# A change to a kernel

A Trainium2 kernel in raw Bass. Each change is traced through the code before it is run; then its result is given, and at the end why.

## The inputs

From the reference program:

~~~python
kernel_name = 'mk_xattn_ffn_d1_seqx_r8_828e6c'
~~~

The reference program's inputs, by name, type and shape:

~~~text
x: float32 [64, 128, 128]
ctx_768: float32 [64, 77, 96]
L0_xattn_q_w: float32 [128, 128]
L0_xattn_q_b: float32 [128]
L0_xattn_kv_w: float32 [96, 256]
L0_xattn_kv_b: float32 [256]
L0_xattn_proj_w: float32 [128, 128]
L0_xattn_proj_b: float32 [128]
L0_ffn_gamma: float32 [128]
L0_ffn_beta: float32 [128]
L0_ffn_router_w: float32 [8, 128]
L0_ffn_W1: float32 [8, 128, 512]
L0_ffn_W2: float32 [8, 512, 128]
~~~

## The kernel

This version passes the check below. Parts that the changes do not touch are left out, as marked.

~~~python
from contextlib import ExitStack
import concourse.bass as bass
from concourse import mybir
F = mybir.dt.float32
R = mybir.dt.float32r
U32 = mybir.dt.uint32
ALU = mybir.AluOpType
ACT = mybir.ActivationFunctionType
AX = mybir.AxisListType
NB, S, D = 64, 128, 128
CS, CD = 77, 96
H, HD = 16, 8
E, FF = 8, 512
BLK = 512
NBLK = (2 * NB * S + E * (BLK - 1)) // BLK
AREA = NB * S + BLK
K1 = 18
# ... lines 18 to 31 stand in the diff
    def __getitem__(self, name):
        if name not in self.made:
            self.made[name] = self.ctx.enter_context(self.nc.semaphore("s_" + name))
        return self.made[name]
class Waiter:
    def __init__(self, eng, sems):
        self.eng, self.sems, self.met = eng, sems, {}
    def wait_ge(self, name, value):
        if value > self.met.get(name, 0):
            self.met[name] = value
            self.eng.wait_ge(self.sems[name], value)
# ... lines 43 to 59 stand in the diff
        return (at(c, "RT") + gap(3) + at(c, "LT") + gap(1) + at(c, "LS") + gap(2) + at(c, "LE") + gap(3)
                + [("TP", c, k) for k in range(13)] + gap(1) + at(c, "RK") + gap(2) + [("TP", c, k) for k in range(13, 17)])
    def rows(c):
        out = []
        for j in range(8):
            out += [("SW", c, j)] + gap(5 if c < NC - 4 else 2)
        return out
    def table(k):
        return ([("TA", k, j) for j in range(13)] + gap(3) + [("TM", k), ("TE", k)] + [("TA", k, j) for j in range(13, 18) if k == 1])
    def counted(c):
        i = COUNTED.index(c)
        return ([("PD",)] if c == NC - 1 else []) + [("TN", i, j) for j in range(3)] + {NC - 4: table(1), NC - 1: table(2)}.get(c, [])
    tails = [[], [], [], []]
    out, blocks = [], False
    scatters = []
    def put(step):
        if step:
            out.append(step)
            if step[:1] == ("TP",) and step[2] == 16:
                if blocks:
                    scatters.extend(("SW", step[1], j) for j in range(8))
                else:
                    tails[2] += gap(3) + rows(step[1])
            if step[:1] == ("TP",) and step[2] == 13 and step[1] in COUNTED:
                tails[3] += counted(step[1])
# ... lines 85 to 124 stand in the diff
    blocks = True
    scatters += [step for step in tails[2] if step]
    tails[2] = []
    results = []
    for step in expert_steps():
# ... lines 130 to 135 left out
        if step[0] == "M1":
            late = step[1] >= 10 and step[2] == 3
            for _ in range(2 if late else 1):
                if scatters:
                    put(scatters.pop(0))
                elif results and step[1] >= 2 + results[0][1]:
                    put(results.pop(0))
        if step[0] == "YT" and step[1] == NBLK - 1:
            for step in results:
# ... lines 145 to 151 stand in the diff
        late = late or step[0] == "BT"
        if step[0] in BANKED:
            k = 2 if late else n % 3
            uses[step] = (k, taken[k])
# ... lines 156 to 161 stand in the diff
def expert_steps():
    out = [("BX", 0), ("BW1", 0), ("BW2", 0), ("BX", 1), ("BW1", 1), ("BW2", 1), ("BX", 2), ("BW1", 2), ("BW2", 2), ("BT", 0)]
# ... lines 164 to 201 left out
def xattn_moe(nc, x, ctx_in, qw, qb, kw, kb, vw, vb, pw, pb, gam, bet, rwT, W1, W2, ident, sel, one24, iota, cst, tok, spare, out):
    st = ExitStack()
    with st:
        sems = Sems(nc, st)
        def tile(ctx, name, shape, dt=F, n=1):
            ts = [ctx.enter_context(nc.sbuf_tensor(f"{name}_{i}" if n > 1 else name, shape, dt)) for i in range(n)]
            return ts[0] if n == 1 else ts
# ... lines 209 to 222 left out
        idf = tile(st, "idf", [128, 128])
# ... lines 224 to 228 left out
        xh = tile(st, "xh", [128, 4, 128], F, 2)
        xTf = tile(st, "xTf", [128, TC])
        x1 = tile(st, "x1", [128, 4, 128], F, 3)
# ... lines 232 to 235 left out
        rs = tile(st, "rs", [128, 3, 4], F, 2)
        ve = tile(st, "ve", [128, 3, 4], F, 2)
        ng = tile(st, "ng", [128, 2, 4], F, 2)
# ... lines 239 to 255 left out
        near, mid = tile(st, "near", [128, 8]), tile(st, "mid", [128, 8])
# ... lines 257 to 274 left out
        sa = ExitStack()
        qwf = tile(sa, "qwf", [128, 128])
        kwf = tile(sa, "kwf", [CD, 128])
        vwf = tile(sa, "vwf", [CD, 128])
# ... lines 279 to 302 stand in the diff
        cum = cum1, tile(sb, "cum2", [128, 24, 24])
        xnb = tile(sb, "xnb", [128, TC], F, 2)
        gh, gl = tile(sb, "gh", [128, TC], R, 2), tile(sb, "gl", [128, TC], R, 2)
        sf = tile(sb, "sf", [128, TC], F, 3)
        sh = tile(sb, "sh", [128, TC], R, 6)
        sl = tile(sb, "sl", [128, TC], R, 6)
        w1 = [ws[:, 0:2, :]] + [t[:, :, :] for t in tile(sb, "w1o", [128, 2, 512], R, 2)]
# ... lines 310 to 315 left out
        rr = tile(sb, "rr", [128, NC, TC])
# ... lines 317 to 323 stand in the diff
            n += step[0] == "SC"
            m += step[0] == "M1"
            scored[step], layered[step] = n, m
# ... lines 327 to 333 stand in the diff
        rows_res = res.rearrange("b n d -> (b n) d")
        def bank(*step):
            s, n = uses[step]
            return pm[s], f"pm{s}", n
        def freed(*step):
            s, n = uses[step]
            return f"pm{s}", n + 1
        qc_done = lambda c, g: freed("QG", c, g)
# ... lines 342 to 344 left out
        def _(eng):
            w = Waiter(eng, sems)
# ... lines 347 to 358 stand in the diff
                    w.wait_ge("cT", c - 2)
# ... lines 360 to 364 left out
            def XT(c):
# ... lines 366 to 368 left out
            def KD(p):
# ... lines 370 to 372 left out
                w.wait_ge("c_kd", s + 1)
# ... lines 374 to 397 stand in the diff
            def WL(e_):
# ... lines 399 to 402 left out
            def WS(e_, k):
# ... lines 404 to 415 left out
            def BX(u):
                if u not in at_row:
                    w.wait_ge("tab", 1 if u < K1 else 2)
                    top = min(u + 4, K1 if u < K1 else NBLK)
                    at_row.update(zip(range(u, top), many(offi, u, top, E * AREA + (E - 2) * BLK)))
                    at_exp.update(zip(range(u, top), many(ebi, u, top, E - 1)))
                    for s in range(2):
                        w.wait_ge(f"sw{s}", 128 * ((NC - 2 - s) // 2 if u < K1 else NC // 2))
# ... lines 424 to 430 stand in the diff
            def BW1(u):
                w.wait_ge("wst", 16 * E)
# ... lines 433 to 445 stand in the diff
                k = c % 4
                w.wait_ge(f"so{k}", 16 * (c // 4))
                last = K1 + 7 if c < 8 else K1 + 12 if c < 12 else NBLK - 1
                for s in range(NYO):
                    w.wait_ge(f"ys{s}", 64 * ((last - s) // NYO + 1))
                load(y0[k][:, :], lines(ys[0:NB * S], c), f"cb{k}")
                load(y1[k][:, :], lines(ys[NB * S:2 * NB * S], c), f"cb{k}")
# ... lines 453 to 460 left out
            for dst, src in ((vwf[:, :], vw), (pwf[:, :], pw), (vbb[:, :], vb), (pbb[:, :], pb), (cols[:, 2:3], gam),
# ... lines 462 to 464 left out
                load(dst, src, "ld_v")
# ... lines 466 to 472 stand in the diff
            for k in range(4):
                w.wait_ge(f"so{k}", 16 * (NC // 4))
        @block.tensor
        def _(eng):
            w = Waiter(eng, sems)
            def three(dst, wh, wl, xh_, xl, name):
                eng.matmul(dst, wl, xh_, start=True, stop=False)
                eng.matmul(dst, wh, xh_, start=False, stop=False)
                eng.matmul(dst, wh, xl, start=False, stop=True).then_inc(sems[name], 1)
# ... lines 482 to 515 left out
                eng.matmul(t[:, :], selr[:, 4 + g, :], ql[:, :], start=False, stop=True).then_inc(sems["qc"], 1)
# ... lines 517 to 522 left out
                eng.matmul(t[:, 0:KC], selr[:, 12 + g, :], kl[:, :], start=False, stop=True).then_inc(sems["kc"], 1)
            def VP(c):
                w.wait_ge("ld_v", N_LDV)
                w.wait_ge(*freed("CT", c))
                t, s, n = bank("VP", c)
                w.wait_ge(s, n)
                for i in range(4):
# ... lines 530 to 581 stand in the diff
                w.wait_ge(s, n)
                for i in range(4):
                    ins = eng.transpose(t[:, i * 128:(i + 1) * 128], zz[c % 2][:, i, 0:128], idf[:, :])
                ins.then_inc(sems["zT"], 1)
            def RT(c):
# ... lines 587 to 611 left out
            def BT(u):
# ... lines 613 to 616 left out
                for q in range(4):
                    ins = eng.transpose(pm[1][:, q * 128:(q + 1) * 128], xb[u % 3][:, q, 0:128], idf[:, :])
                ins.then_inc(sems["bT"], 1)
            def M1(u, f):
                k = 4 * u + f
                w.wait_ge(f"w1{u % 3}", 16 * (u // 3 + 1))
# ... lines 623 to 636 stand in the diff
                fs = slice(f * 128, (f + 1) * 128)
                eng.matmul(t[:, :], w2[u % 3][:, 1, fs], sh[k % 6][:, :], start=(f == 0), stop=False)
                eng.matmul(t[:, :], w2[u % 3][:, 0, fs], sh[k % 6][:, :], start=False, stop=False)
                eng.matmul(t[:, :], w2[u % 3][:, 0, fs], sl[k % 6][:, :], start=False, stop=(f == 3)).then_inc(sems["M2"], 1)
# ... lines 641 to 658 left out
        def _(eng):
# ... lines 660 to 692 left out
            def QG(c, g):
                if g % 2 == 0:
                    return
# ... lines 696 to 737 stand in the diff
                w.wait_ge("ld_v", N_LDV)
                w.wait_ge("rt", c - 1)
                eng.activation(xn[c % 2][:, :], t[:, :], ACT.Identity, bias=cols[:, 3:4],
                               scale=cols[:, 2:3]).then_inc(sems[s], 1)
            def LE(c):
                w.wait_ge(*freed("RT", c))
                eng.activation(sm[c % 2][:, 1, :, :], sm[c % 2][:, 0, :, :], ACT.Exp, scale=1.0 / TEMP).then_inc(sems["r2"], 1)
            def WS(e_, k):
                s = e_ % 2
                w.wait_ge(f"wr{s}", 32 * (e_ // 2 + 1))
# ... lines 748 to 754 stand in the diff
            def M1(u, f):
                k = 4 * u + f
# ... lines 757 to 765 stand in the diff
                w.wait_ge("yT", u)
                w.wait_ge("M2", 4 * u + 4)
                w.wait_ge("yX", u - 1)
                eng.copy(yT[u % 2][:, :], (pm[0], po)[u % 2][:, :]).then_inc(sems["yT"], 1)
# ... lines 770 to 777 stand in the diff
        @block.vector
        def _(eng):
            w = Waiter(eng, sems)
            def stats(c, k, src, *i4):
                if c >= 1:
                    w.wait_ge(f"mv{k}", 4 * c)
                for i in i4:
                    eng.bn_stats(bst[:, k, i, :], src[:, i, :]).then_inc(sems[f"bst{k}"], 1)
            def aggr(c, k):
                w.wait_ge(f"bst{k}", 4 * c + 4)
                if c >= 2:
                    w.wait_ge(f"rs{k}", c - 1)
                    w.wait_ge(f"nm_{k}", c - 1)
# ... lines 791 to 800 stand in the diff
                t, s, _ = bank("QP", c)
                w.wait_ge("qh", c + 1)
                w.wait_ge("qc", 4 * c)
                eng.scalar_tensor_tensor(ql[:, :], t[:, :], cols[:, 0:1], qh[:, :].bitcast(F), ALU.add, ALU.subtract).then_inc(sems[s], 1)
            def KL(c):
                t, s, _ = bank("KP", c)
# ... lines 807 to 809 left out
            def QG(c, g):
                if g % 2:
                    return
# ... lines 813 to 821 stand in the diff
                w.wait_ge("v", c + 1)
# ... lines 823 to 863 stand in the diff
# ... lines 864 to 873 left out
                eng.tensor_reduce(s4[c % 2][:, 0, :], logits(c), AX.X, ALU.max).then_inc(sems["router"], 1)
# ... lines 875 to 877 left out
                                  ALU.subtract).then_inc(sems[bank("RT", c)[1]], 1)
# ... lines 879 to 883 left out
                    eng.tensor_reduce(r[:, 1, :], p[:, 1, :, :], AX.X, ALU.add).then_inc(sems["router"], 1)
                elif k == 1:
                    ready(c, "r3")
                    eng.reciprocal(r[:, 2, :], r[:, 1, :]).then_inc(sems["router"], 1)
# ... lines 888 to 890 left out
                                      ALU.mult).then_inc(sems["router"], 1)
# ... lines 892 to 894 left out
                        eng.max(m8[b][:, i, :], p[:, 2, i, :]).then_inc(sems["router"], 1)
# ... lines 896 to 898 left out
                        eng.max_index(i8[b][:, i, :], m8[b][:, i, :], p[:, 2, i, :]).then_inc(sems["router"], 1)
                elif k == 7:
                    ready(c, "r7")
                    eng.tensor_copy(if8[b][:, :, :], i8[b][:, :, :]).then_inc(sems["router"], 1)
# ... lines 903 to 907 left out
                                      ALU.is_equal).then_inc(sems["router"], 1)
# ... lines 909 to 911 left out
                    eng.tensor_tensor(msk[:, 2:6, :], oh[b][:, 0, :, :], oh[b][:, 1, :, :], ALU.add).then_inc(sems["router"], 1)
# ... lines 913 to 918 left out
                    eng.tensor_tensor(msum[:, 2:6, :], msk[:, 2:6, :], msk[:, 1:5, :], ALU.add).then_inc(sems["router"], 1)
# ... lines 920 to 922 left out
                                             ALU.add).then_inc(sems["router"], 1)
# ... lines 924 to 929 left out
                    eng.tensor_scalar(tokf[(c + 1) % 2][:, :], tokf[b][:, :], float(TC), None, ALU.add).then_inc(sems["router"], 1)
# ... lines 931 to 946 left out
                                      ALU.mult).then_inc(sems["router"], 1)
# ... lines 948 to 950 left out
                                      ALU.add).then_inc(sems["router"], 1)
# ... lines 952 to 972 left out
            def TA(k, j):
# ... lines 974 to 976 left out
                step = lambda ins: ins.then_inc(sems["ta"], 1)
# ... lines 978 to 984 stand in the diff
                        step(eng.tensor_scalar(line[1][:, 1:2], p512[:, :], float(K1 * BLK), None, ALU.add))
# ... lines 986 to 1026 left out
            def TE(k):
                t, s, _ = bank("TM", k)
# ... lines 1029 to 1032 left out
                eng.tensor_copy(ebi[:, lo:hi], v[:, :, 1]).then_inc(sems["tab"], 1)
# ... lines 1034 to 1040 stand in the diff
                eng.tensor_tensor(w8[:, :, :, :], xb[u % 3][:, :, 128:144].rearrange("p q (a e) -> p q a e", a=2),
                                  tab[:, u, 2:10].unsqueeze(1).unsqueeze(1).to_broadcast([128, 4, 2, 8]), ALU.mult).then_inc(sems["w8"], 1)
                w.wait_ge("xnb", u + 1)
                w.wait_ge("M1", 4 * (u - 1))
                eng.tensor_copy(gh[s][:, :], xnb[s][:, :]).then_inc(sems["gh"], 1)
                w.wait_ge("gh", u + 1)
                eng.tensor_tensor(gl[s][:, :], xnb[s][:, :], gh[s][:, :].bitcast(F), ALU.subtract).then_inc(sems["gl"], 1)
# ... lines 1048 to 1076 left out
            def YA(c):
# ... lines 1078 to 1081 left out
                w.wait_ge("rr", 16 * NC)
                eng.tensor_tensor(y0[k][:, :], y1[k][:, :], rr[:, c, :], ALU.add).then_inc(sems["yr"], 1)
# ... lines 1084 to 1090 stand in the diff
            eng.memset(msum[:, 0:2, :], 0.0).then_inc(sems["c_v"], 1)
            eng.memset(mcum[:, 0, :], 0.0).then_inc(sems["c_v"], 1)
            for i in range(2):
                eng.memset(past[i][:, 0:1], 1.0).then_inc(sems["c_v"], 1)
                eng.memset(upto[i][:, 0:1], 0.0).then_inc(sems["c_v"], 1)
            eng.memset(past[1][:, 25:26], 0.0).then_inc(sems["c_v"], 1)
            eng.memset(span[0][:, 0:8], 0.0).then_inc(sems["c_v"], 1)
# ... lines 1098 to 1106 left out
        def _(eng):
# ... lines 1108 to 1114 stand in the diff
                                      ALU.mult).then_inc(sems[name], 1)
            def A2(c):
# ... lines 1117 to 1120 left out
                eng.tensor_scalar(ng[b][:, 0, :], mv[b][:, 0, :, 0], -1.0, None, ALU.mult).then_inc(sems["nm_0"], 1)
                w.wait_ge("ve0", c + 1)
                eng.tensor_tensor(rs[b][:, 0, :], ve[b][:, 0, :], nhalf[:, 0, :], ALU.pow).then_inc(sems["rs0"], 1)
# ... lines 1124 to 1137 stand in the diff
                w.wait_ge("zz", 4 * (c - 1))
                w.wait_ge("xr", 4 * (c - 1))
                eng.tensor_scalar(ve[b][:, 1, :], mv[b][:, 1, :, 1], EPS, None, ALU.add).then_inc(sems["ve1"], 1)
# ... lines 1141 to 1217 left out
def kernel(**inputs):
# ... lines 1219 to 1238 left out
    for name, a in args:
        a = np.ascontiguousarray(a)
        arrays[f"in_{name}"] = a
        aps.append(nc.dram_tensor(f"in_{name}", a.shape, mybir.dt.from_np(a.dtype), kind="ExternalInput").ap())
# ... lines 1243 to 1246 left out
~~~

## The check

Each version is built for the chip and then run in the instruction-level simulator with its race detector on. The run must end, and the outputs must be finite and agree with the reference within bounds. A version can fail by a data race, a semaphore race, a deadlock, NaN or inf, wrong values, a read of memory that it has not written, or a refusal by the build. The simulator fills memory that was never written with NaN and refuses most reads of bytes that still belong to an earlier tile.

## Change 1, to the kernel above

~~~diff
--- before.py
+++ after.py
@@ -18,14 +18,15 @@
 NYO = 8
 ROW = 144
 NC = NB // 4
+NP = NB // 2
 TC = 4 * S
 KC = 4 * CS
 SCALE = float(HD) ** -0.5
 EPS = 1e-5
 TEMP = 1.5
-N_LDW, N_LDV, N_CV = 6 * 16, 13 * 16, 15
+N_LDW, N_LDV, N_CV = 6 * 16, 13 * 16, 21
 ONE_EPS, EPS_EPS = 1.0 + EPS, EPS * EPS
-SLOTS = "SC0 Pv2 ST0 ON SC1 Pv3 ST1 MT SC2 ST2 PR Pu0 OT SC3 ST3 Pu1"
+SLOTS = "ST0 EX00 SC00 EX01 SC01 PV SC02 SC03 OE ON ST1 EX10 SC10 EX11 SC11 OT SC12 SC13 MT PR ND"
 class Sems:
     def __init__(self, nc, ctx):
         self.nc, self.ctx, self.made = nc, ctx, {}
@@ -43,17 +44,16 @@
 def stage_order():
     at = lambda c, *names: [(n, c) for n in names] if 0 <= c < NC else []
     gap = lambda n: [None] * n
-    def front(c0, i):
-        c, n = c0 + 1, c0 + 2
-        if i == 0:
-            return at(c, "CT", "XT", "XP") + [None]
-        if i == 1:
-            return at(c, "KP") + [None] + at(c, "KL", "QP") + [None] + at(c, "QL") + at(n, "LX") + [None]
-        if i == 2:
-            two = [("KG", c, 0), ("KG", c, 1), ("KG", c, 2), ("KG", c, 3), ("QG", c, 0), ("QG", c, 1)]
-            return (two if 0 <= c < NC else []) + at(n, "A0", "A1", "A2")
-        two = [("QG", c, 2), ("QG", c, 3)]
-        return (two if 0 <= c < NC else []) + at(c, "VP") + at(n, "XH")
+    def front(s):
+        k, odd = divmod(s, 2)
+        if odd:
+            c = k + 1
+            kg = [("KG", c, g) for g in range(4)] + [("KD", 2 * c)] if 0 <= c < NC else []
+            qg = [("QG", c, g) for g in range(4)] if 0 <= c < NC else []
+            return at(k + 2, "XH") + kg + at(k + 2, "XP") + qg
+        c = k + 1
+        return (([("KD", 2 * k + 1)] if 0 <= k < NC else []) + at(c, "CT", "XT") + gap(1) + at(c, "KP") + gap(1) + at(c, "KL", "QP") + gap(1) + at(c, "QL")
+                + at(k, "VP") + at(k + 2, "A0", "A1", "A2") + at(k + 3, "LX"))
     def norms(c):
         return at(c, "B0", "B1", "B2") + gap(22) + at(c, "B3", "XR") + gap(12) + at(c, "ZT", "XS") + gap(4)
     def router(c):
@@ -85,40 +85,36 @@
     def go():
         for steps in tails:
             put(steps.pop(0) if steps else None)
-    ok = lambda b: 0 <= b < NB
-    for t in range(-8, NB + 4):
-        c0, i = divmod(t, 4)
-        if i == 1 and 0 <= c0 - 2 < NC:
-            tails[0] += norms(c0 - 2)
-        if i == 1 and 0 <= c0 - 3 < NC:
-            tails[1] += router(c0 - 3)
-        if t >= 4 and t % 6 == 4 and t // 6 < E:
-            put(("WL", t // 6))
-        if t >= 5 and t % 6 in (5, 0) and (t - 5) // 6 < E:
-            put(("WS", (t - 5) // 6, 0 if t % 6 == 5 else 1))
-        near = front(c0, i)
+    ok = lambda p: 0 <= p < NP
+    for s in range(-6, NP + 4):
+        k, odd = divmod(s, 2)
+        if odd and 0 <= k - 2 < NC:
+            tails[0] += norms(k - 2)
+        if odd and 0 <= k - 4 < NC:
+            tails[1] += router(k - 4)
+        if s >= 2 and s % 3 == 2 and s // 3 < E:
+            put(("WL", s // 3))
+        if s >= 4 and s % 3 in (1, 2) and (s - 4) // 3 < E:
+            put(("WS", (s - 4) // 3, s % 3 - 1))
         steps = []
-        if t % 2 == 1 and ok(t + 1):
-            put(("KD", (t + 1) // 2))
-        if t % 2 == 0 and ok(t):
-            steps.append(("QD", t // 2))
-        of = {"SC": ("SC", t), "ST": ("ST", t - 2), "Pv": ("PV", t - 3), "Pu": ("PV", t - 2), "ON": ("ON", t - 4),
-              "MT": ("MT", t - 1), "PR": ("PR", t - 4), "OT": ("OT", t - 3)}
-        for s in SLOTS.split():
-            name, b = of[s[:2]]
-            if ok(b):
-                steps.append((name, b, int(s[2:])) if s[2:] else (name, b))
+        for name in SLOTS.split():
+            p = s - {"ST": 1, "EX": 1, "SC": 0, "PV": 2, "OE": 2, "OT": 2, "ON": 3, "PR": 3, "MT": 0, "ND": 0}[name[:2]]
+            if ok(p):
+                steps.append((name[:2], p, *(int(d) for d in name[2:])))
+        near = front(s)
         n = max(len(steps), 1)
         fed = 0
         for k in range(n):
             if k < len(steps):
                 put(steps[k])
+                go()
             while near and fed < len(near) * (k + 1) // n:
                 put(near[fed])
+                go()
                 fed += 1
-            go()
         for step in near[fed:]:
             put(step)
+            go()
     tails[1] += gap(max(len(tails[0]) - len(tails[1]), 0) + 3) + router(NC - 2)
     tails[0] += norms(NC - 1)
     tails[1] += gap(max(len(tails[0]) - len(tails[1]), 0) + 5) + router(NC - 1)
@@ -145,7 +141,7 @@
                 put(step)
     return out
 COUNTED = (7, 11, 12, 15)
-BANKED = ("XT", "QP", "CT", "KP", "QG", "KG", "VP", "MT", "OT", "ON", "PR", "ZT", "RT", "RK", "TM")
+BANKED = ("SC", "XT", "QP", "CT", "KP", "QG", "KG", "VP", "MT", "OT", "ON", "PR", "ZT", "RT", "RK", "TM")
 def bank_uses(order):
     uses, taken, n, late = {}, [0, 0, 0], 0, False
     for step in order:
@@ -156,6 +152,7 @@
             taken[k] += 1
             n += 1
     return uses, taken
+NX = 6
 LAG = 3
 SHARED = 10
 FIRST_SUM = 29
@@ -279,24 +276,23 @@
         pwf = tile(sa, "pwf", [128, 128])
         vbb = tile(sa, "vbb", [CS, 128])
         pbb = tile(sa, "pbb", [128, 128])
-        xin = tile(sa, "xin", [128, 4, 128], F, 4)
+        xin = tile(sa, "xin", [128, 4, 128], F, NX)
         cin = tile(sa, "cin", [CS, 4, CD], F, 3)
         cf = tile(sa, "cf", [CD, KC], F, 2)
         qh, ql = tile(sa, "qs", [128, TC], R, 2)
         kh, kl = tile(sa, "ks", [128, KC], R, 2)
         qc = tile(sa, "qc", [128, 4, 4, S], R, 2)
         kc = tile(sa, "kc", [128, 4, 4, CS], R, 2)
-        qd = tile(sa, "qd", [128, 2, 4, 4, S], R, 2)
         kd = tile(sa, "kd", [128, 2, 4, 4, CS], R, 2)
-        v9 = tile(sa, "v9", [CS, 4 * H, 9], F, 2)
-        P = tile(sa, "P", [CS, 4 * S], F, 4)
-        mx = tile(sa, "mx", [128, 16], F, 2)
-        nm = tile(sa, "nm", [16, 128], R, 2)
+        v18 = tile(sa, "v18", [CS, 2, 2, H, 18], F, 2)
+        P = tile(sa, "P", [CS, 4, 4, S], F, 4)
+        mx = tile(sa, "mx", [128, 32], F, 2)
+        nm = tile(sa, "nm", [32, 128], R, 2)
         osb = tile(sa, "osb", [128, 4, 128], F, 2)
-        rd = tile(sa, "rd", [128, 16], F, 2)
-        on = tile(sa, "on", [128, 128], F, 2)
+        rd = tile(sa, "rd", [128, 2, H], F, 2)
+        on = tile(sa, "on", [128, 2, 128], F, 2)
         wr = tile(sa, "wr", [128, 2, 512], F, 2)
-        oT = tile(sa, "oT", [128, 128], F, 2)
+        oT = tile(sa, "oT", [128, 2, 128], F, 2)
         sa.close()
         sb = ExitStack()
         xb = [xb0] + tile(sb, "xb", [128, 4, ROW], F, 2)
@@ -317,7 +313,8 @@
         y0, y1 = tile(sb, "y0", [128, TC], F, 4), tile(sb, "y1", [128, TC], F, 4)
         sb.close()
         pt = lambda name, n: [st.enter_context(nc.psum_tensor(f"{name}{i}", [128, 512], F)) for i in range(n)]
-        pm, ps, pT, po = pt("pm", 3), pt("ps", 2), pt("pt", 2), pt("po", 1)[0]
+        pm, po = pt("pm", 3), pt("po", 1)[0]
+        pT = st.enter_context(nc.psum_tensor("pt", [128, 4, 512], F))
         order = stage_order()
         scored, layered, n, m = {}, {}, 0, 0
         for step in order:
@@ -327,7 +324,7 @@
         uses, taken_a = bank_uses(order)
         before = bank_uses(order[:order.index(("BT", 0))])[1]
         flat = lambda t: t[:, :, :].rearrange("p a b -> p (a b)")
-        hid = ps + pT
+        hid = [pT[:, k, :] for k in range(4)]
         W2v = W2.rearrange("e (k p) d -> e p k d", p=128)
         lines = lambda a, c: a[TC * c:TC * (c + 1), :].rearrange("(p q) d -> p (q d)", p=128)
         rows_out = out.rearrange("b n d -> (b n) d")
@@ -347,12 +344,12 @@
             def load(dst, src, name):
                 eng.dma_start(dst, src).then_inc(sems[name], 16)
             def x_load(c):
-                load(xin[c % 4][:, :, :], x[4 * c:4 * c + 4].rearrange("b n d -> n b d"), f"lx{c % 4}")
+                load(xin[c % NX][:, :, :], x[4 * c:4 * c + 4].rearrange("b n d -> n b d"), f"lx{c % NX}")
             def c_load(c):
                 load(cin[c % 3][:, :, :], ctx_in[4 * c:4 * c + 4].rearrange("b m d -> m b d"), f"lc{c % 3}")
             def LX(c):
-                if c >= 4:
-                    w.wait_ge(*freed("PR", 4 * (c - 4) + 3))
+                if c >= NX:
+                    w.wait_ge(*freed("PR", 2 * (c - NX) + 1))
                 if c >= 1:
                     x_load(c)
                 if c >= 3:
@@ -374,24 +371,8 @@
                 if p >= 2:
                     w.wait_ge("S", 8 * (p - 1))
                 for j in range(4):
-                    load(kd[s][32 * j:32 * j + 32, :, :, j, :].rearrange("p i g m -> p (i g) m").bitcast(F),
-                         kc[c % 2][32 * j:32 * j + 32, i:i + 2, :, :].rearrange("p i g m -> p (i g) m").bitcast(F), f"kd{s}")
-            def QD(p):
-                c, i, s = p // 2, 2 * (p % 2), p % 2
-                for g in range(4):
-                    w.wait_ge(*qc_done(c, g))
-                w.wait_ge("c_qd", s + 1)
-                if p >= 2:
-                    w.wait_ge("T", 8 * (p - 1))
-                for j in range(4):
-                    load(qd[s][32 * j:32 * j + 32, :, :, j, :].rearrange("p i g m -> p (i g) m").bitcast(F),
-                         qc[c % 2][32 * j:32 * j + 32, i:i + 2, :, :].rearrange("p i g m -> p (i g) m").bitcast(F), f"qd{s}")
-            def MT(b):
-                p = b // 2
-                w.wait_ge(*freed("MT", b))
-                w.wait_ge(f"qd{p % 2}", 64 * (p // 2 + 1))
-                load(qd[p % 2][24:25, b % 2, :, :, :].rearrange("p g j n -> p (g j) n").bitcast(F), nm[b % 2][:, :].bitcast(F),
-                     f"nm{b % 2}")
+                    load(kd[s][32 * j:32 * j + 24, :, :, j, :].rearrange("p i g m -> p (i g) m").bitcast(F),
+                         kc[c % 2][32 * j:32 * j + 24, i:i + 2, :, :].rearrange("p i g m -> p (i g) m").bitcast(F), f"kd{s}")
             def XS(c):
                 w.wait_ge("xr", 4 * c + 4)
                 load(res[4 * c:4 * c + 4].rearrange("b n d -> n b d"), xr[c % 2][:, :, :], f"sx{c % 2}")
@@ -424,7 +405,7 @@
                     if u >= K1:
                         w.wait_ge("pads", 16 * (E + 1))
                 if u == 1:
-                    w.wait_ge(*freed("PR", NB - 1))
+                    w.wait_ge(*freed("PR", NP - 1))
                 w.wait_ge("bT", u - 2)
                 w.wait_ge("w8", u - 2)
                 load(flat(xb[u % 3]), xs[bass.ds(at_row[u], BLK), :].rearrange("(p q) w -> p (q w)", p=128), f"xb{u % 3}")
@@ -433,13 +414,13 @@
                 w.wait_ge("wlo", 2 * E)
                 w.wait_ge("M1", 4 * (u - 2))
                 if u == 1:
-                    w.wait_ge(*freed("PR", NB - 1))
+                    w.wait_ge(*freed("PR", NP - 1))
                 load(w1[u % 3].bitcast(F), wsd[bass.ds(at_exp[u], 1), 0:2].rearrange("e a p w -> p (e a) w"), f"w1{u % 3}")
             def BW2(u):
                 w.wait_ge("M2", 4 * (u - 2))
                 load(w2[u % 3].bitcast(F), wsd[bass.ds(at_exp[u], 1), 2:4].rearrange("e a p w -> p (e a) w"), f"w2{u % 3}")
             def RL(c):
-                w.wait_ge(*freed("PR", NB - 1))
+                w.wait_ge(*freed("PR", NP - 1))
                 w.wait_ge(f"sx{c % 2}", 16 * (c // 2 + 1))
                 load(rr[:, c, :], lines(rows_res, c), "rr")
             def YL(c):
@@ -466,7 +447,7 @@
             load(tokf[0][:, :], tok, "ld_t")
             load(xs[E * AREA:, :].rearrange("(p q) w -> p (q w)", q=4), spare[BLK:, :].rearrange("(p q) w -> p (q w)", q=4), "pads")
             w.wait_ge("ld_t", 16)
-            stages = {"LX": LX, "XT": XT, "KD": KD, "QD": QD, "MT": MT, "XS": XS, "WL": WL, "WS": WS, "PD": PD, "BX": BX, "BW1": BW1, "BW2": BW2, "RL": RL, "YL": YL}
+            stages = {"LX": LX, "XT": XT, "KD": KD, "XS": XS, "WL": WL, "WS": WS, "PD": PD, "BX": BX, "BW1": BW1, "BW2": BW2, "RL": RL, "YL": YL}
             for name, *at in order:
                 if name in stages:
                     stages[name](*at)
@@ -530,52 +511,62 @@
                     ins = eng.matmul(t[0:CS, i * 128:(i + 1) * 128], cf[c % 2][:, i * CS:(i + 1) * CS], vwf[:, :],
                                      start=True, stop=True)
                 ins.then_inc(sems["v"], 1)
-            def SC(b, g):
-                c, i, p, k = b // 4, b % 4, b // 2, 4 * b + g
+            def SC(p, i, g):
+                c, n_ = p // 2, 2 * (p % 2) + i
                 w.wait_ge(*qc_done(c, g))
                 w.wait_ge(f"kd{p % 2}", 64 * (p // 2 + 1))
-                w.wait_ge("mx", k - 1)
-                eng.matmul(ps[k % 2][:, 0:KC], qc[c % 2][:, i, g, :], kd[p % 2][:, b % 2, g, :, :], start=True,
+                t, s, n = bank("SC", p, i, g)
+                w.wait_ge(s, n)
+                eng.matmul(t[:, 0:KC], qc[c % 2][:, n_, g, :], kd[p % 2][:, i, g, :, :], start=True,
                            stop=True).then_inc(sems["S"], 1)
-            def MT(b):
-                w.wait_ge("mx", 4 * b + 4)
-                t, s, n = bank("MT", b)
-                w.wait_ge(s, n)
-                eng.transpose(t[0:16, 0:128], mx[b % 2][:, :], idf[:, :]).then_inc(sems["mT"], 1)
-            def ST(b, g):
-                c, i, p, k = b // 4, b % 4, b // 2, 4 * b + g
-                w.wait_ge(f"nm{b % 2}", 16 * (b // 2 + 1))
-                w.wait_ge("p", k - 1)
-                eng.matmul(pT[k % 2][0:CS, :], kc[c % 2][:, i, g, :], qd[p % 2][:, b % 2, g, :, :], start=True,
-                           stop=True).then_inc(sems["T"], 1)
-            def PV(b, g):
-                c, i, k = b // 4, b % 4, 4 * b + g
+            def MT(p):
+                w.wait_ge(*freed("SC", p, 1, 3))
+                t, s, n = bank("MT", p)
+                w.wait_ge(s, n)
+                eng.transpose(t[0:32, 0:128], mx[p % 2][:, :], idf[:, :]).then_inc(sems["mT"], 1)
+            def ST(p, i):
+                c, n_ = p // 2, 2 * (p % 2) + i
+                w.wait_ge(f"nm{p % 2}", 64 * (p // 2 + 1))
+                w.wait_ge("p", 2 * (2 * p + i))
+                for g in range(4):
+                    for j in range(4):
+                        at_j = slice(32 * j, 32 * j + 32)
+                        ins = eng.matmul(pT[0:CS, j, g * S:(g + 1) * S], kc[c % 2][at_j, n_, g, :], qc[c % 2][at_j, n_, g, :],
+                                         start=True, stop=True)
+                ins.then_inc(sems["T"], 1)
+            def PV(p):
+                c = p // 2
                 w.wait_ge(*freed("VP", c))
                 w.wait_ge("c_v", N_CV)
-                w.wait_ge("p", k + 1)
-                if g == 0:
-                    w.wait_ge("osb", b)
-                for j in range(4):
-                    ins = eng.matmul(po[32 * j:32 * j + 9, g * 128:(g + 1) * 128], v9[c % 2][:, i * H + 4 * g + j, :],
-                                     P[k % 4][:, j * S:(j + 1) * S], start=True, stop=True)
+                w.wait_ge("p", 4 * p + 4)
+                w.wait_ge("osb", p)
+                for g in range(4):
+                    for i in range(2):
+                        for j in range(4):
+                            ins = eng.matmul(po[32 * j:32 * j + 18, g * 128:(g + 1) * 128], v18[c % 2][:, p % 2, i, 4 * g + j, :],
+                                             P[(2 * p + i) % 4][:, j, g, :], start=(i == 0), stop=(i == 1))
                 ins.then_inc(sems["Og"], 1)
-            def OT(b):
-                w.wait_ge("osb", b + 1)
-                t, s, n = bank("OT", b)
+            def OT(p):
+                w.wait_ge("osb", p + 1)
+                t, s, n = bank("OT", p)
                 w.wait_ge(s, n)
                 for g in range(4):
-                    ins = eng.transpose(t[:, g * 128:(g + 1) * 128], osb[b % 2][:, g, :], idf[:, :])
+                    ins = eng.transpose(t[:, g * 128:(g + 1) * 128], osb[p % 2][:, g, :], idf[:, :])
                 ins.then_inc(sems["oX"], 1)
-            def ON(b):
-                w.wait_ge(*freed("OT", b))
-                t, s, n = bank("ON", b)
-                w.wait_ge(s, n)
-                eng.transpose(t[:, 0:128], on[b % 2][:, :], idf[:, :]).then_inc(sems["onT"], 1)
-            def PR(b):
-                w.wait_ge(*freed("ON", b))
-                t, s, n = bank("PR", b)
-                w.wait_ge(s, n)
-                eng.matmul(t[:, 0:128], oT[b % 2][:, :], pwf[:, :], start=True, stop=True).then_inc(sems["pr"], 1)
+            def ON(p):
+                w.wait_ge(*freed("OT", p))
+                t, s, n = bank("ON", p)
+                w.wait_ge(s, n)
+                for i in range(2):
+                    ins = eng.transpose(t[:, i * 128:(i + 1) * 128], on[p % 2][:, i, :], idf[:, :])
+                ins.then_inc(sems["onT"], 1)
+            def PR(p):
+                w.wait_ge(*freed("ON", p))
+                t, s, n = bank("PR", p)
+                w.wait_ge(s, n)
+                for i in range(2):
+                    ins = eng.matmul(t[:, i * 128:(i + 1) * 128], oT[p % 2][:, i, :], pwf[:, :], start=True, stop=True)
+                ins.then_inc(sems["pr"], 1)
             def ZT(c):
                 w.wait_ge("zz", 4 * c + 4)
                 t, s, n = bank("ZT", c)
@@ -623,14 +614,14 @@
                 w.wait_ge("gl", u + 1)
                 w.wait_ge("sh", k - 3)
                 fs = slice(f * 128, (f + 1) * 128)
-                three(hid[k % 4][:, :], w1[u % 3][:, 0, fs], w1[u % 3][:, 1, fs], gh[u % 2][:, :], gl[u % 2][:, :], "M1")
+                three(hid[k % 4], w1[u % 3][:, 0, fs], w1[u % 3][:, 1, fs], gh[u % 2][:, :], gl[u % 2][:, :], "M1")
             def M2(u, f):
                 k = 4 * u + f
                 w.wait_ge(f"w2{u % 3}", 16 * (u // 3 + 1))
                 w.wait_ge("sl", k + 1)
                 if k == 0:
                     w.wait_ge("pm0", before[0])
-                    w.wait_ge("osb", NB)
+                    w.wait_ge("osb", NP)
                 if f == 0:
                     w.wait_ge("yT", u - 1)
                 t = (pm[0], po)[u % 2]
@@ -696,42 +687,43 @@
                 t, s, _ = bank("QG", c, g)
                 w.wait_ge("qc", 4 * c + g + 1)
                 if c >= 2:
-                    w.wait_ge("S", 16 * (c - 1))
-                    for p in (2 * c - 4, 2 * c - 3):
-                        w.wait_ge(f"qd{p % 2}", 64 * (p // 2 + 1))
+                    w.wait_ge("T", 4 * (c - 1))
                 eng.copy(qc[c % 2][:, :, g, :], t[:, :].rearrange("p (i n) -> p i n", i=4)).then_inc(sems[s], 1)
             def KG(c, g):
                 t, s, _ = bank("KG", c, g)
                 w.wait_ge("kc", 4 * c + g + 1)
                 if c >= 2:
-                    w.wait_ge("T", 16 * (c - 1))
-                    for p in (2 * c - 4, 2 * c - 3):
-                        w.wait_ge(f"kd{p % 2}", 64 * (p // 2 + 1))
+                    w.wait_ge("T", 4 * (c - 1))
                 eng.activation(kc[c % 2][:, :, g, :], t[:, 0:KC].rearrange("p (i n) -> p i n", i=4), ACT.Identity,
                                bias=cols[:, 4:5]).then_inc(sems[s], 1)
-            def MT(b):
-                t, s, _ = bank("MT", b)
-                w.wait_ge("mT", b + 1)
-                if b >= 2:
-                    w.wait_ge(f"nm{b % 2}", 16 * (b // 2))
-                eng.copy(nm[b % 2][:, :], t[0:16, 0:128]).then_inc(sems[s], 1)
-            def ST(b, g):
-                k = 4 * b + g
-                w.wait_ge("T", k + 1)
-                w.wait_ge("Og", k - 3)
-                eng.activation(P[k % 4][:, :], pT[k % 2][0:CS, :], ACT.Exp, scale=SCALE).then_inc(sems["p"], 1)
-            def PV(b, g):
-                if g < 3:
-                    return
-                w.wait_ge("Og", 4 * b + 4)
-                w.wait_ge("oX", b - 1)
+            def MT(p):
+                t, s, _ = bank("MT", p)
+                w.wait_ge("mT", p + 1)
+                if p >= 2:
+                    w.wait_ge(f"nm{p % 2}", 64 * (p // 2))
+                eng.copy(nm[p % 2][:, :], t[0:32, 0:128]).then_inc(sems[s], 1)
+            def ND(p):
+                c, i = p // 2, 2 * (p % 2)
+                w.wait_ge(*freed("MT", p))
+                for j in range(4):
+                    eng.dma_start(qc[c % 2][32 * j + 24:32 * j + 25, i:i + 2, :, :].rearrange("p i g n -> p (i g) n").bitcast(F),
+                                  nm[p % 2][8 * j:8 * j + 8, :].bitcast(F)).then_inc(sems[f"nm{p % 2}"], 16)
+            def EX(p, i, h):
+                w.wait_ge("T", 2 * p + i + 1)
+                w.wait_ge("Og", p - 1)
+                two = slice(2 * h, 2 * h + 2)
+                eng.activation(P[(2 * p + i) % 4][:, two, :, :], pT[0:CS, two, :].rearrange("m j (g n) -> m j g n", g=4), ACT.Exp,
+                               scale=SCALE).then_inc(sems["p"], 1)
+            def OE(p):
+                w.wait_ge("Og", p + 1)
+                w.wait_ge("oX", p - 1)
                 w.wait_ge("c_v", N_CV)
-                eng.copy(osb[b % 2][:, :, :], po[:, :]).then_inc(sems["osb"], 1)
-            def ON(b):
-                t, s, _ = bank("ON", b)
-                w.wait_ge("onT", b + 1)
-                w.wait_ge("pr", b - 1)
-                eng.copy(oT[b % 2][:, :], t[:, 0:128]).then_inc(sems[s], 1)
+                eng.copy(osb[p % 2][:, :, :], po[:, :]).then_inc(sems["osb"], 1)
+            def ON(p):
+                t, s, _ = bank("ON", p)
+                w.wait_ge("onT", p + 1)
+                w.wait_ge("pr", p - 1)
+                eng.copy(oT[p % 2][:, :, :], t[:, 0:256].rearrange("p (i d) -> p i d", i=2)).then_inc(sems[s], 1)
             def ZT(c):
                 t, s, _ = bank("ZT", c)
                 w.wait_ge("zT", c + 1)
@@ -748,7 +740,7 @@
                 w.wait_ge("wst", 16 * e_)
                 eng.copy(ws[:, 2 * k, :], wr[s][:, k, :]).then_inc(sems["whi"], 1)
             def BT(u):
-                w.wait_ge(*freed("PR", NB - 1))
+                w.wait_ge(*freed("PR", NP - 1))
                 w.wait_ge("bT", u + 1)
                 w.wait_ge("gl", u - 1)
                 eng.activation(xnb[u % 2][:, :], pm[1][:, :], ACT.Identity, bias=cols[:, 3:4], scale=cols[:, 2:3]).then_inc(sems["xnb"], 1)
@@ -757,9 +749,9 @@
                 t = hid[k % 4]
                 w.wait_ge("M1", k + 1)
                 w.wait_ge("sl", k - 2)
-                eng.activation(sf[k % 3][:, :], t[:, :], ACT.Silu).then_inc(sems["sf"], 1)
+                eng.activation(sf[k % 3][:, :], t, ACT.Silu).then_inc(sems["sf"], 1)
                 w.wait_ge("M2", k - 5)
-                eng.activation(sh[k % 6][:, :], t[:, :], ACT.Silu).then_inc(sems["sh"], 1)
+                eng.activation(sh[k % 6][:, :], t, ACT.Silu).then_inc(sems["sh"], 1)
             def YC(u):
                 if SHARED <= u < FIRST_SUM:
                     return
@@ -770,8 +762,8 @@
             def YS(c):
                 w.wait_ge("yr", c + 1)
                 eng.dma_start(lines(rows_out, c), y0[c % 4][:, :]).then_inc(sems[f"so{c % 4}"], 16)
-            stages = {"XT": XT, "QP": QP, "CT": CT, "KP": KP, "QG": QG, "KG": KG, "MT": MT, "ST": ST, "PV": PV, "ON": ON, "ZT": ZT,
-                      "LE": LE, "WS": WS, "BT": BT, "M1": M1, "YC": YC, "YS": YS}
+            stages = {"XT": XT, "QP": QP, "CT": CT, "KP": KP, "QG": QG, "KG": KG, "MT": MT, "ND": ND, "EX": EX, "OE": OE, "ON": ON,
+                      "ZT": ZT, "LE": LE, "WS": WS, "BT": BT, "M1": M1, "YC": YC, "YS": YS}
             for name, *at in order:
                 if name in stages:
                     stages[name](*at)
@@ -791,10 +783,10 @@
                 for i in range(4):
                     eng.bn_aggr(mv[c % 2][:, k, i, :], bst[:, k, i, :]).then_inc(sems[f"mv{k}"], 1)
             def A0(c):
-                w.wait_ge(f"lx{c % 4}", 16 * (c // 4 + 1))
-                stats(c, 0, xin[c % 4], 0, 1)
+                w.wait_ge(f"lx{c % NX}", 16 * (c // NX + 1))
+                stats(c, 0, xin[c % NX], 0, 1)
             def A1(c):
-                stats(c, 0, xin[c % 4], 2, 3)
+                stats(c, 0, xin[c % NX], 2, 3)
             def A2(c):
                 aggr(c, 0)
             def QL(c):
@@ -813,9 +805,7 @@
                 t, s, _ = bank("QG", c, g)
                 w.wait_ge("qc", 4 * c + g + 1)
                 if c >= 2:
-                    w.wait_ge("S", 16 * (c - 1))
-                    for p in (2 * c - 4, 2 * c - 3):
-                        w.wait_ge(f"qd{p % 2}", 64 * (p // 2 + 1))
+                    w.wait_ge("T", 4 * (c - 1))
                 eng.tensor_copy(qc[c % 2][:, :, g, :], t[:, :].rearrange("p (i n) -> p i n", i=4)).then_inc(sems[s], 1)
             def VP(c):
                 t, s, _ = bank("VP", c)
@@ -823,41 +813,40 @@
                 w.wait_ge("ld_v", N_LDV)
                 w.wait_ge("c_v", N_CV)
                 if c >= 2:
-                    w.wait_ge("Og", 16 * (c - 1))
-                for i in range(4):
-                    ins = eng.tensor_tensor(v9[c % 2][:, i * H:(i + 1) * H, 0:8],
-                                            t[0:CS, i * 128:(i + 1) * 128].rearrange("p (h d) -> p h d", h=H),
-                                            vbb[:, :].rearrange("p (h d) -> p h d", h=H), ALU.add)
-                    if i == 3:
-                        ins.then_inc(sems[s], 1)
-            def SC(b, g):
-                k = 4 * b + g
-                w.wait_ge("S", k + 1)
-                w.wait_ge("mT", b - 1)
-                eng.tensor_reduce(mx[b % 2][:, 4 * g:4 * g + 4], ps[k % 2][:, 0:KC].rearrange("p (j m) -> p j m", j=4),
-                                  AX.X, ALU.max, negate=True).then_inc(sems["mx"], 1)
-            def OT(b):
-                t, s, _ = bank("OT", b)
-                v = t[:, :].rearrange("p (h r) -> p h r", r=32)
-                w.wait_ge("oX", b + 1)
-                if b >= 2:
-                    w.wait_ge(*freed("OT", b - 2))
-                eng.reciprocal(rd[b % 2][:, :], v[:, :, 8]).then_inc(sems["rd"], 1)
-                w.wait_ge("rd", b + 1)
-                w.wait_ge("onT", b - 1)
-                eng.tensor_tensor(on[b % 2][:, :].rearrange("p (h d) -> p h d", d=8), v[:, :, 0:8],
-                                  rd[b % 2][:, :].unsqueeze(2).to_broadcast([128, 16, 8]), ALU.mult).then_inc(sems[s], 1)
-            def PR(b):
-                c, i = b // 4, b % 4
-                t, s, _ = bank("PR", b)
-                w.wait_ge("pr", b + 1)
+                    w.wait_ge("Og", 2 * (c - 1))
+                v = t[0:CS, :].rearrange("p (u i h d) -> p u i h d", u=2, i=2, h=H)
+                b = vbb[:, :].rearrange("p (h d) -> p h d", h=H).unsqueeze(1).to_broadcast([CS, 2, H, 8])
+                eng.tensor_tensor(v18[c % 2][:, :, 0, :, 0:8], v[:, :, 0, :, :], b, ALU.add)
+                eng.tensor_tensor(v18[c % 2][:, :, 1, :, 9:17], v[:, :, 1, :, :], b, ALU.add).then_inc(sems[s], 1)
+            def SC(p, i, g):
+                t, s, _ = bank("SC", p, i, g)
+                w.wait_ge("S", 8 * p + 4 * i + g + 1)
+                w.wait_ge("mT", p - 1)
+                eng.tensor_reduce(mx[p % 2][:, 4 * i + g:32:8], t[:, 0:KC].rearrange("p (j m) -> p j m", j=4),
+                                  AX.X, ALU.max, negate=True).then_inc(sems[s], 1)
+            def OT(p):
+                t, s, _ = bank("OT", p)
+                v = t[:, :].rearrange("p (h r) -> p h r", r=32)[:, :, 0:18].rearrange("p h (i r) -> p i h r", i=2)
+                w.wait_ge("oX", p + 1)
+                if p >= 2:
+                    w.wait_ge(*freed("OT", p - 2))
+                eng.reciprocal(rd[p % 2][:, :, :], v[:, :, :, 8]).then_inc(sems["rd"], 1)
+                w.wait_ge("rd", p + 1)
+                w.wait_ge("onT", p - 1)
+                eng.tensor_tensor(on[p % 2][:, :, :].rearrange("p i (h d) -> p i h d", d=8), v[:, :, :, 0:8],
+                                  rd[p % 2][:, :, :].unsqueeze(3).to_broadcast([128, 2, H, 8]), ALU.mult).then_inc(sems[s], 1)
+            def PR(p):
+                c, i = p // 2, 2 * (p % 2)
+                t, s, _ = bank("PR", p)
+                w.wait_ge("pr", p + 1)
                 w.wait_ge("xp", 4 * c + 4)
                 if c >= 3:
                     w.wait_ge("xr", 4 * (c - 2))
-                eng.tensor_tensor(x1[c % 3][:, i, :], t[:, 0:128], xin[c % 4][:, i, :], ALU.add).then_inc(sems[s], 1)
+                eng.tensor_tensor(x1[c % 3][:, i:i + 2, :], t[:, 0:256].rearrange("p (i d) -> p i d", i=2), xin[c % NX][:, i:i + 2, :],
+                                  ALU.add).then_inc(sems[s], 1)
             def B0(c):
-                for b in range(4 * c, 4 * c + 4):
-                    w.wait_ge(*freed("PR", b))
+                for p in (2 * c, 2 * c + 1):
+                    w.wait_ge(*freed("PR", p))
                 stats(c, 1, x1[c % 3], 0, 1)
             def B1(c):
                 stats(c, 1, x1[c % 3], 2, 3)
@@ -978,7 +967,7 @@
                 if j == 0:
                     w.wait_ge("tn", 9 if k == 1 else 12)
                     if k == 2:
-                        w.wait_ge(*freed("PR", NB - 1))
+                        w.wait_ge(*freed("PR", NP - 1))
                     if k == 1:
                         step(eng.tensor_tensor(span[0][:, 8:16], near[:, :], span[0][:, 16:24], ALU.min))
                     else:
@@ -1034,7 +1023,7 @@
                 eng.tensor_copy(tab[:, lo:hi, :], v).then_inc(sems[s], 1)
             def BT(u):
                 s = u % 2
-                w.wait_ge(*freed("PR", NB - 1))
+                w.wait_ge(*freed("PR", NP - 1))
                 w.wait_ge(f"xb{u % 3}", 16 * (u // 3 + 1))
                 w.wait_ge(*freed("TM", 1 if u < K1 else 2))
                 w.wait_ge("w4", u)
@@ -1084,7 +1073,10 @@
             eng.memset(po[:, :], 0.0).then_inc(sems["c_v"], 1)
             eng.memset(nhalf[:, :, :], -0.5).then_inc(sems["c_v"], 1)
             for i in range(2):
-                eng.memset(v9[i][:, :, :], 1.0).then_inc(sems["c_v"], 1)
+                eng.memset(v18[i][:, :, 0, :, 8], 1.0).then_inc(sems["c_v"], 1)
+                eng.memset(v18[i][:, :, 0, :, 9:18], 0.0).then_inc(sems["c_v"], 1)
+                eng.memset(v18[i][:, :, 1, :, 0:9], 0.0).then_inc(sems["c_v"], 1)
+                eng.memset(v18[i][:, :, 1, :, 17], 1.0).then_inc(sems["c_v"], 1)
                 eng.memset(osb[i][:, :, :], 0.0).then_inc(sems["c_v"], 1)
             eng.memset(ones[:, :], 1.0).then_inc(sems["c_v"], 1)
             eng.memset(msk[:, 0:2, :], 0.0).then_inc(sems["c_v"], 1)
@@ -1108,7 +1100,6 @@
             w = Waiter(eng, sems)
             def clear(i):
                 eng.memset(kd[i][:, :, :, :, :].bitcast(F), 0.0).then_inc(sems["c_kd"], 1)
-                eng.memset(qd[i][:, :, :, :, :].bitcast(F), 0.0).then_inc(sems["c_qd"], 1)
             def apply(c, dst, src, shift, factor, name):
                 for i in range(4):
                     eng.tensor_scalar(dst[:, i, :], src[:, i, :], shift[:, i:i + 1], factor[:, i:i + 1], ALU.add,
@@ -1124,14 +1115,14 @@
             def XH(c):
                 w.wait_ge("xT", c - 1)
                 w.wait_ge("rs0", c + 1)
-                apply(c, xh[c % 2], xin[c % 4], ng[c % 2][:, 0, :], rs[c % 2][:, 0, :], "xh")
+                apply(c, xh[c % 2], xin[c % NX], ng[c % 2][:, 0, :], rs[c % 2][:, 0, :], "xh")
                 if c == 0:
                     clear(1)
             def XP(c):
                 w.wait_ge("ld_v", N_LDV)
                 w.wait_ge("xh", 4 * c + 4)
                 for i in range(4):
-                    eng.tensor_tensor(xin[c % 4][:, i, :], xin[c % 4][:, i, :], pbb[:, :], ALU.add).then_inc(sems["xp"], 1)
+                    eng.tensor_tensor(xin[c % NX][:, i, :], xin[c % NX][:, i, :], pbb[:, :], ALU.add).then_inc(sems["xp"], 1)
             def B2(c):
                 b = c % 2
                 w.wait_ge("mv1", 4 * c + 4)
~~~

### Trace

1. Hunks in order.
- Constants: NP = 32, N_CV 15→21, new SLOTS. `front`, the main loop range and offsets, and the places where `go()` is called all change. SC joins BANKED.
- Tiles: NX = 6 for xin; v18, mx, nm, rd, on and oT hold pairs, a P tile one batch of a pair; qd is removed. PSUM is pm 3, po 1, pt 4 banks.
- Sync: KD copies 24 rows; QD and the MT DMA go; LX, BX, BW1 and RL waits move to pairs.
- Tensor: SC, MT, ST, PV, OT, ON and PR per pair. Scalar: QG/KG waits, MT, ND (four DMAs), EX, OE, ON.
- Vector: VP into v18, SC max, OT, PR, B0; memsets for v18. Pool: `clear` without qd, xin indices.

2. c_v count. Per i, one v9 memset becomes four, so the total grows by 2*3 = 6, and 15+6 = 21. The printed total goes from 16 to 22, so the wait still stops one short, at the same last memset (`span[0]`). It covers po, v18 and osb.

3. PSUM. 3+1+4 = 8 banks. In ST, row tile j writes `pT[0:CS, j, ...]`, which is bank j. The Trainium skill's PSUM page warns about different row tiles in one bank; here each row tile has its own. ST waits `"p", 2*(2*p+i)`, so all earlier EX reads of pT are finished.

4. PV. `start=(i == 0), stop=(i == 1)` on quadrant j, columns g. Order for g=0: i=0 over j=0..3, then i=1 over the same. A start at g=1 clears bits of finished columns only, and data stays, as the Trainium skill's PSUM page states. Zeros at v18 slots 9:18 (i=0) and 0:9 (i=1) keep batches in rows 0..8 and 9..17. PV(p) waits p ≥ 4p+4, and EX gives 4 per pair. P[(2p+i)%4] is rewritten after Og ≥ p-1, which is PV(p-2). Sound.

5. nm path. SC writes mx columns 4i+g, +8, +16, +24, that is 8j+4i+g. After the transpose, rows 8j..8j+7 are (i g), matching `qc[32j+24, i:i+2]` as (i g) n. ND gives 64 per pair; ST waits 64*(p//2+1) and MT(p) waits 64*(p//2). SC(p) reads of qc row 24 end before MT(p). kd row 24 stays zero from `clear`, since KD copies 24 rows. Whether cols[:,4] is 1 on every row 32j+24 is in left-out lines; this is not guessed at.

6. Could removing the kd/qd waits in QG and KG expose a rewrite? Both now wait T ≥ 4(c-1), which is every ST through pair 2c-3. On TensorE each ST(p) follows SC(p), which waited kd in full, and ST waited nm. QG(c) is placed at s=2c-1 and ST(2c-3) at s=2c-2, so there is no cycle. These T waits close it.

7. Front timing. LX(c) is at s=2c-6 and needs PR(2c-11), placed at s=2c-8. VP(c) is at s=2c and needs PV(2c-3), at s=2c-1. KD(p) needs S ≥ 8(p-1), SC(p-2), two pairs earlier. All precede.

8. End of the loop. `for s in range(-6, NP + 4)` runs s to 35. The rule is `if odd and 0 <= k - 2 < NC: tails[0] += norms(k - 2)`. First trip: s=5, k=2, norms(0). Middle: s=17, k=8, norms(6). s=33: k=16, norms(14). s=35: k=17, norms(15). NC is 16, so 15 is admitted. After the loop the unchanged line `tails[0] += norms(NC - 1)` adds norms(15) again. In the old loop the last i==1 trip was t=65, c0=16, giving norms(14) only. Is the duplicate dropped? `put` does `if step: out.append(step)`, with no filter. Routers use k-4, so s=35 gives router(13), and 14 and 15 follow once: no duplicate there.

9. Banks under the duplicate. `uses[step] = (k, taken[k])` is overwritten, so both ZT(15) calls use the second entry. At s=35 there are no slot steps, so tails[0] still holds all of norms(14), then norms(15) twice. router(14) was padded past the first norms(15), so RT(14) and RK(14) fall between the two ZT(15). With those two uses the second ZT lands three uses later, in the first one's bank, with n three higher: TensorE waits on its own free. It waits on RT(14) and RK(14) too, still behind it. TensorE would stall there.

10. What does VectorE do meanwhile? Routers 12 and 13 take about 68 tail positions and the first ZT(15) is near 78, so they lie before the stall. The second B0(15), B1(15), B2(15) come later, and their own waits need nothing from that ZT: the PR waits are met and `mv1` ≥ 60 is met. The four bn_stats write bst[:,1,i]. Then aggr asks `w.wait_ge(f"bst{k}", 4 * c + 4)` = 64, which the first pass already recorded in `Waiter.met`, so no wait is emitted. bn_aggr reads bst right behind the bn_stats writes. The Trainium skill's VectorE page says the DRAIN does not make a same-engine read-after-write safe. Nothing orders this pair.

11. The second aggr also rewrites mv[1] for chunk 15 with only rs1 and nm_1 ≥ 14 required, while Pool's first B2(15) reads those bytes. That requirement does not name chunk 15's read.

12. Other new operands: `v[:, :, :, 8]`, the 4-D OT multiply, ACT reading two banks in EX, and po[32j:32j+18] with column tile 32j are within limits found for their engines.

13. Weighing. The forecast is failure from the doubled norms(15). Two faults follow: an unordered bst pair in VectorE's queue, and TensorE stuck at ZT(15). The bst pair is adjacent on VectorE's queue and its own waits need nothing from the stalled step, so if VectorE reaches it the race should be met before the stop is noticed. A deadlock report is the close second.

Verdict before the run: it fails with a data race (chance of passing: 6 in 100).

### Result

The version deadlocked.

~~~text
DeadlockException: Deadlock detected!
simulate(): machine quiescent with 57 timeline(s) still parked — deadlock:
  core 0 I-10525: parked on SemWait { wait: SyncWait { sync_type: semaphore, id: 122, ant_name: Some("s_S"), wait_mode: sem_ge_imm, wait_value: Some(74), wait_reg: None }, receive_overhead_ns: 7 }
  core 0 I-13839: parked on SemWait { wait: SyncWait { sync_type: semaphore, id: 133, ant_name: Some("s_sw0"), wait_mode: sem_ge_imm, wait_value: Some(128), wait_reg: None }, receive_overhead_ns: 8 }
  core 0 I-189: parked on SemWait { wait: SyncWait { sync_type: semaphore, id: 114, ant_name: Some("s_pm1"), wait_mode: sem_ge_imm, wait_value: Some(59), wait_reg: None }, receive_overhead_ns: 0 }
[cut]
~~~

## Trying a fix

I-10525 waits S ≥ 74 = 8*9+1+1: VectorE at SC(9,0,1), s=9, before the doubled norms. RT(0), SC(9,0,0), KG(5,0), SC(9,0,1) are consecutive bank uses, so the last reuses RT(0)'s bank. LS(0), its VectorE release, stands six `go()` later, after SC(9,0,1): a cycle, set off by SC in BANKED and the extra `go()` calls. I-13839's sw0 ≥ 128 likely is Pool's B3(2) awaiting SW(0), which `k - 4` places later. At s=28 the shortened front puts SC12, SC13, MT, PR between QP and QL: the same slip. A repair needs each release before the third later use, SW(c-2) before B3(c), one norms(15). Mending the order keeps the pair design: RT, LT, LS adjacent, RK late, `k - 3`, constant front length, loop end 35.

~~~diff
--- before.py
+++ after.py
@@ -58,6 +58,6 @@
         return at(c, "B0", "B1", "B2") + gap(22) + at(c, "B3", "XR") + gap(12) + at(c, "ZT", "XS") + gap(4)
     def router(c):
-        return (at(c, "RT") + gap(3) + at(c, "LT") + gap(1) + at(c, "LS") + gap(2) + at(c, "LE") + gap(3)
-                + [("TP", c, k) for k in range(13)] + gap(1) + at(c, "RK") + gap(2) + [("TP", c, k) for k in range(13, 17)])
+        return (at(c, "RT", "LT", "LS") + gap(6) + at(c, "LE") + gap(3)
+                + [("TP", c, k) for k in range(13)] + gap(3) + at(c, "RK") + [("TP", c, k) for k in range(13, 17)])
     def rows(c):
         out = []
@@ -87,10 +87,10 @@
             put(steps.pop(0) if steps else None)
     ok = lambda p: 0 <= p < NP
-    for s in range(-6, NP + 4):
+    for s in range(-6, NP + 3):
         k, odd = divmod(s, 2)
         if odd and 0 <= k - 2 < NC:
             tails[0] += norms(k - 2)
-        if odd and 0 <= k - 4 < NC:
-            tails[1] += router(k - 4)
+        if odd and 0 <= k - 3 < NC:
+            tails[1] += router(k - 3)
         if s >= 2 and s % 3 == 2 and s // 3 < E:
             put(("WL", s // 3))
@@ -103,4 +103,5 @@
                 steps.append((name[:2], p, *(int(d) for d in name[2:])))
         near = front(s)
+        near += gap((11 if odd else 15) - len(near))
         n = max(len(steps), 1)
         fed = 0
~~~

LS(0) now follows RT(0) with no bank use between. Counted in `go()` calls from router(0), SW(0,7) stands at 78 and B3(2) at 93. Padding repeats the full interleave at s=28, and only the line after the loop adds norms(15). The router keeps 34 entries. The risk lies in the left-out drain after the loop, the release of RK, and races in the expert phase that the stop hid. Passing is somewhat likelier than not. Chance of passing: 60 in 100.

The patched version passed the check.

The run confirms that the four edits together end the deadlock; the patched version was not run on a chip. It cures the fault by placing LS(0) before the third later bank use. It gives up the gaps that separated RT, LT and LS, while the pair design stays. No run tested the RK move, `k - 3`, the padding or the loop end alone, and the sw0 reading rests on left-out Pool lines. If it holds and Pool issues SW itself, the order with `k - 4` locks Pool by itself: counted from router(0), B3(2) stands at 25 and SW(0,7) at 78. The extra `go()` calls did not set off the bank cycle: with one `go()` per slot, LS(0) would follow slot 6, SC(9,0,2), still behind SC(9,0,1). Before BT(0), a release before the third later use is enough but not always needed: a later one locks if an earlier step of its own engine depends on that use.

## Why change 1 failed

The rule comes from the code: each engine issues its steps in `order`, and a reused bank waits for its release. Before BT(0), `k = 2 if late else n % 3` gives the third later banked step the same bank, so a release must not stand behind a step of its own engine that needs that reuse or a TensorE step queued behind it. A chip would hang too. Before the change SC had its own `ps` banks.

The trace in hindsight. Step 7 concluded "All precede" after checking only LX, VP and KD. Step 1 had listed "SC joins BANKED" and the moved `go()` calls, yet no step walked RT, LT and LS, or QP and QL once the front shortens, through the three-bank rotation. Running s = 9 by hand from the printed SLOTS, `front` and `router` shows the third banked step before LS.

Step 8's duplicate norms(15) is real in the printed code, and the patched version removes it by ending the loop at `NP + 3`. The failing run stopped at pair 9, so the effects that steps 9 to 11 draw from it were not reached. Step 10's figures are off, though the order it draws from them holds: counted from s = 35, routers 12 and 13 end after 58 positions and the first ZT(15) stands at 84. Step 13 ranked a possible race at chunk 15 above everything, although a certain stop at pair 9 comes far earlier.

To carry over. When a step joins a rotating bank pool or the interleaving of the order changes, count the pool users between each bank's write and its release. If the reuse comes before the release, and so does a step of the releasing engine that waits for the reuse or for anything the writing engine issues behind it, the queues lock.
